# Start-up of a two-layer depthwise convolution kernel: zeroing spread over engines, filter stores split, second-layer filter preparation moved into the first iteration

A Trainium2 kernel in raw Bass, reviewed for correctness before it was run.

## The reference

~~~python
import numpy as np
import jax
import jax.numpy as jnp
def _softmax(x, axis=-1):
    return jax.nn.softmax(x, axis=axis)
def _gelu(x):
    return jax.nn.gelu(x, approximate=True)
def _silu(x):
    return jax.nn.silu(x)
def _sigmoid(x):
    return jax.nn.sigmoid(x)
def _layernorm(x, axis=-1, eps=1e-05):
    m = jnp.mean(x, axis=axis, keepdims=True)
    v = jnp.var(x, axis=axis, keepdims=True)
    return (x - m) / jnp.sqrt(v + eps)
def _scatter_add(tgt, idx, src, axis=0):
    return tgt.at[idx].add(src)
def _segment_sum(src, seg, n):
    return jax.ops.segment_sum(src, seg, n)
kernel_name = 'mk_conv_preact_d2_conv_nchw384_r2_940166'
def setup_inputs(seed: int=0):
    np.random.seed(seed)
    _w = jnp.asarray
    def _rec_inputs():
        import jax
        import jax.numpy as jnp
        _gk = jax.random.key(seed)
        x = -0.0001476 + 0.9999 * jax.random.normal(jax.random.fold_in(_gk, 1), (32, 192, 56, 56), jnp.float32)
        return x
    x = _rec_inputs()
    def _L0_conv_setup():
        import jax, jax.numpy as jnp
        import numpy as np
        DIM = 192
        KERNEL = 31
        PAD = KERNEL // 2
        key = jax.random.key(seed)
        k1, k2 = jax.random.split(key)
        x = jax.random.normal(k1, (32, DIM, 56, 56), dtype=jnp.float32)
        weight = jax.random.normal(k2, (DIM, 1, KERNEL, KERNEL), dtype=jnp.float32)
        bias_term = jnp.zeros((DIM,), dtype=jnp.float32)
        return {'x': x, 'weight': weight, 'bias_term': bias_term}
    _L0_conv_all = _L0_conv_setup()
    _L0_conv_in = {k: v for k, v in _L0_conv_all.items() if k in ('weight', 'bias_term')}
    del _L0_conv_all
    def _L1_conv_setup():
        import jax, jax.numpy as jnp
        import numpy as np
        from jax import lax
        PLANES = 192
        N_POINTS = 4
        KERNEL_SIZE = 11
        INIT_RADIUS = 2.0 * (2.0 / KERNEL_SIZE)
        def _make_kernels(weight_coord, radius, weights):
            K = KERNEL_SIZE
            lin = jnp.linspace(-1.0, 1.0, K)
            gy, gx = jnp.meshgrid(lin, lin, indexing='ij')
            kernel_coord = jnp.stack([gy, gx], axis=0).reshape(2, K * K)
            diff = weight_coord[:, :, None, :] - kernel_coord.T[None, None, :, :]
            diff = jnp.transpose(diff, (0, 1, 3, 2)).reshape(1, N_POINTS, 2, K, K)
            d = jax.nn.relu(1.0 - jnp.abs(diff).sum(axis=2) / radius)
            kernels = jnp.matmul(weights, d.reshape(1, N_POINTS, K * K)).reshape(PLANES, K, K)
            kernels = jnp.flip(jnp.transpose(kernels, (0, 2, 1)), axis=1)
            return kernels
        key = jax.random.key(seed)
        k1, k2, k3 = jax.random.split(key, 3)
        x = jax.random.normal(k1, (16, PLANES, 32, 32), dtype=jnp.float32)
        weight_coord = jnp.clip(0.2 * jax.random.normal(k2, (1, N_POINTS, 2), dtype=jnp.float32), -1.0, 1.0)
        radius = jnp.full((1, N_POINTS, 1, 1), INIT_RADIUS, dtype=jnp.float32)
        weights = 0.02 * jax.random.normal(k3, (1, PLANES, N_POINTS), dtype=jnp.float32)
        return {'x': x, 'weight_coord': weight_coord, 'radius': radius, 'weights': weights}
    _L1_conv_all = _L1_conv_setup()
    _L1_conv_in = {k: v for k, v in _L1_conv_all.items() if k in ('weight_coord', 'radius', 'weights')}
    del _L1_conv_all
    return {'x': x, 'L0_conv_weight': _L0_conv_in['weight'], 'L0_conv_bias_term': _L0_conv_in['bias_term'], 'L1_conv_weight_coord': _L1_conv_in['weight_coord'], 'L1_conv_radius': _L1_conv_in['radius'], 'L1_conv_weights': _L1_conv_in['weights']}
def reference(x, L0_conv_weight, L0_conv_bias_term, L1_conv_weight_coord, L1_conv_radius, L1_conv_weights):
    import jax
    import jax.numpy as jnp
    def _L0_conv_ref(x, weight, bias_term):
        import jax, jax.numpy as jnp
        import numpy as np
        DIM = 192
        KERNEL = 31
        PAD = KERNEL // 2
        out = jax.lax.conv_general_dilated(x, weight, window_strides=(1, 1), padding=[(PAD, PAD), (PAD, PAD)], dimension_numbers=('NCHW', 'OIHW', 'NCHW'), feature_group_count=DIM)
        return out + bias_term[None, :, None, None]
    def _L1_conv_ref(x, weight_coord, radius, weights):
        import jax, jax.numpy as jnp
        import numpy as np
        from jax import lax
        PLANES = 192
        N_POINTS = 4
        KERNEL_SIZE = 11
        INIT_RADIUS = 2.0 * (2.0 / KERNEL_SIZE)
        def _make_kernels(weight_coord, radius, weights):
            K = KERNEL_SIZE
            lin = jnp.linspace(-1.0, 1.0, K)
            gy, gx = jnp.meshgrid(lin, lin, indexing='ij')
            kernel_coord = jnp.stack([gy, gx], axis=0).reshape(2, K * K)
            diff = weight_coord[:, :, None, :] - kernel_coord.T[None, None, :, :]
            diff = jnp.transpose(diff, (0, 1, 3, 2)).reshape(1, N_POINTS, 2, K, K)
            d = jax.nn.relu(1.0 - jnp.abs(diff).sum(axis=2) / radius)
            kernels = jnp.matmul(weights, d.reshape(1, N_POINTS, K * K)).reshape(PLANES, K, K)
            kernels = jnp.flip(jnp.transpose(kernels, (0, 2, 1)), axis=1)
            return kernels
        kernels = _make_kernels(weight_coord, radius, weights)
        pad = KERNEL_SIZE // 2
        out = lax.conv_general_dilated(x, kernels[:, None, :, :], window_strides=(1, 1), padding=[(pad, pad), (pad, pad)], dimension_numbers=('NCHW', 'OIHW', 'NCHW'), feature_group_count=PLANES)
        return out
    def _gn(v, G=32, eps=1e-05):
        B_, C_, H_, W_ = v.shape
        g = v.reshape(B_, G, C_ // G, H_, W_)
        m = jnp.mean(g, axis=(2, 3, 4), keepdims=True)
        s = jnp.var(g, axis=(2, 3, 4), keepdims=True)
        return ((g - m) / jnp.sqrt(s + eps)).reshape(v.shape)
    def _ln_c(v, eps=1e-06):
        m = jnp.mean(v, axis=1, keepdims=True)
        s = jnp.var(v, axis=1, keepdims=True)
        return (v - m) / jnp.sqrt(s + eps)
    def _ln_t(v, eps=1e-05):
        m = jnp.mean(v, axis=-1, keepdims=True)
        s = jnp.var(v, axis=-1, keepdims=True)
        return (v - m) / jnp.sqrt(s + eps)
    def _to_tokens(v):
        B_, C_, H_, W_ = v.shape
        return v.reshape(B_, C_, H_ * W_).transpose(0, 2, 1)
    def _from_tokens(t, like):
        B_, C_, H_, W_ = like.shape
        return t.transpose(0, 2, 1).reshape(B_, C_, H_, W_)
    x = x + _L0_conv_ref(_gn(x), L0_conv_weight, L0_conv_bias_term)
    x = x + _L1_conv_ref(_gn(x), L1_conv_weight_coord, L1_conv_radius, L1_conv_weights)
    return x
_drawn_inputs = setup_inputs
def setup_inputs(seed=0):
    import zlib
    import numpy as np
    out = dict(_drawn_inputs(seed))
    spreads = {'L0_conv_bias_term': (0.0, 2.0), 'L1_conv_radius': (0.3636363744735718, 0.6)}
    factors = {'L1_conv_weight_coord': 43.915, 'L1_conv_weights': 30.854}
    for name, (base, spread) in spreads.items():
        noise = np.random.default_rng([zlib.crc32(name.encode()), seed]).standard_normal(out[name].shape)
        drawn = base * np.exp(spread * noise) if base else spread * noise
        out[name] = jnp.asarray(drawn.astype(out[name].dtype))
    for name, factor in factors.items():
        out[name] = (out[name] * factor).astype(out[name].dtype)
    return out
~~~

## The kernel before

This version passed the check below.

~~~python
from contextlib import ExitStack
import concourse.bass as bass
from concourse import mybir
ALU = mybir.AluOpType
ACT = mybir.ActivationFunctionType
AX_X = mybir.AxisListType.X
F32 = mybir.dt.float32
F32R = mybir.dt.float32r
P = 128
B, C, H, W = 32, 192, 56, 56
GROUPS = 32
CG = C // GROUPS
BANDS = 4
HB = 16
HB_LAST = H - (BANDS - 1) * HB
RUN = HB * W
HALF = RUN // 2
HALVES = H * W // HALF
M = 2 * H
JW = W // 2
N = JW * B
BANK = 512
JH = JW // 2
N_OP = (2 * JH + JH + 1) * B
CP = 96
CT = C // CP
K1, K2 = 31, 11
POINTS = 4
EPS = 1e-5
X_RING = 4
H_RING = 3
P_RING = 2
T_RING = 2
AHEAD = 2
SLOTS = 2 * CG
NORM_STEPS = 24
class Filter:
    def __init__(self, K):
        self.K = K
        self.pad = K // 2
        self.top = (self.pad + 1) // 2
        self.D = 2 * self.top + 1
        near = range(-self.top - 1, self.top + 1)
        self.evens = [m for m in near if abs(2 * m) <= self.top]
        self.odds = [m for m in near if abs(2 * m + 1) <= self.top]
        self.sums = [m for m in near if m in self.evens or m in self.odds]
        self.base = 2 * self.sums[0]
        self.width = 2 * len(self.sums)
        self.L = self.D + len(self.sums)
        self.half = 2 * self.L
        self.row = 2 * self.half
        self.block = H * self.row
        self.windows = []
        for q in range(BANDS):
            first, last = HB * q, min(H, HB * q + HB) - 1
            self.windows.append((max(0, first - self.pad), min(H - 1, last + self.pad) + 1))
        self.margin = HB - 1
        self.rows = K + 2 * self.margin
        self.padded = self.rows * self.row
        self.pitch = (self.rows - self.margin) * self.row
    def taps(self, parity_in, parity_out):
        column = (parity_in - parity_out + self.pad) % 2
        shift = (column - parity_in + parity_out - self.pad) // 2
        return column, shift - self.base, len(range(column, self.K, 2))
    def products(self):
        return [
            (0, 0, JH, JH + 1, [(m, 2 * m + self.top) for m in self.evens]),
            (JH, 0, JH, JH, [(m, 2 * m + 1 + self.top) for m in self.odds]),
            (2 * JH, -1, JH + 1, JH, [(m, self.D + m - self.sums[0]) for m in self.sums]),
        ]
def job(i, s):
    if isinstance(i, int) and i == 0:
        return s
    if isinstance(i, int) and i == GROUPS:
        return SLOTS * i - SLOTS + s
    return i * SLOTS + (s - CG)
def slots(i):
    if isinstance(i, int) and i == 0:
        return range(CG)
    if isinstance(i, int) and i == GROUPS:
        return range(CG, SLOTS)
    return range(SLOTS)
def ring(i, s, size):
    return job(i if isinstance(i, int) else 1, s) % size
def later(i, s, k):
    s += k
    if isinstance(i, int) and i == 0:
        return (i, s) if s < CG else (1, s - CG)
    if s < SLOTS:
        return i, s
    if isinstance(i, int) and i == GROUPS:
        return None
    if isinstance(i, int) and i == GROUPS - 1:
        return GROUPS, s - SLOTS + CG
    return i + 1, s - SLOTS
def positive(value):
    return not isinstance(value, int) or value > 0
def conv_norm_kernel(nc, x, weight1, bias, coord, radius, weight2, out):
    f1, f2 = Filter(K1), Filter(K2)
    with ExitStack() as ctx:
        def sb(name, shape, dt=F32):
            return ctx.enter_context(nc.sbuf_tensor(name, shape, dt))
        def sem(name):
            return ctx.enter_context(nc.semaphore(name))
        raw = sb("raw", [P, X_RING, CG * RUN])
        scratch = sb("scratch", [P, RUN])
        xt = sb("xt", [P, B + N + B])
        xs = sb("xs", [P, (JH + 1) * B])
        x_hi = sb("x_hi", [P, H_RING, N_OP], F32R)
        x_lo = sb("x_lo", [P, H_RING, N_OP], F32R)
        p0 = sb("p0", [P, (JH + 1) * B])
        p1 = sb("p1", [P, JH * B])
        yt = sb("yt", [P, N])
        toep1 = sb("toep1", [P, T_RING, f1.block], F32R)
        toep2 = sb("toep2", [P, T_RING, f2.block], F32R)
        bias_all = sb("bias_all", [P, C])
        part1 = sb("part1", [P, 2, CG, 6])
        part2 = sb("part2", [P, 2, CG, 6])
        norm1 = sb("norm1", [P, 2])
        norm2 = sb("norm2", [P, 2])
        agg = sb("agg", [P, 2, 2])
        halves = sb("halves", [B, 2, HALVES])
        halves_tmp = sb("halves_tmp", [B, 2, HALVES])
        small = sb("small", [B, 8])
        w2_src = sb("w2_src", [CP, CT, POINTS])
        coord_all = sb("coord_all", [CP, POINTS * 2])
        radius_all = sb("radius_all", [CP, POINTS])
        lin = sb("lin", [CP, 2, K2])
        dist = sb("dist", [CP, 2, K2])
        dist_raw = sb("dist_raw", [CP, 2, K2])
        hat = sb("hat", [CP, K2 * K2])
        taps2 = sb("taps2", [CP, CT, K2 * K2])
        acc = ctx.enter_context(nc.psum_tensor("acc", [P, P_RING, 3, BANK], F32))
        padded1 = nc.dram_tensor("padded1", [C, 2, f1.padded], F32)
        padded2 = nc.dram_tensor("padded2", [C, 2, f2.padded], F32)
        x_landed = sem("x_landed")
        w_landed = sem("w_landed")
        params_landed = sem("params_landed")
        toep1_landed = [sem(f"toep1_landed{k}") for k in range(T_RING)]
        toep2_landed = [sem(f"toep2_landed{k}") for k in range(T_RING)]
        bufs_zeroed = sem("bufs_zeroed")
        toep_zeroed = sem("toep_zeroed")
        taps_chain = sem("taps_chain")
        taps_laid = sem("taps_laid")
        w_hi_ready = sem("w_hi_ready")
        w_lo_ready = sem("w_lo_ready")
        padded_stored = sem("padded_stored")
        parts1_ready = sem("parts1_ready")
        parts2_ready = sem("parts2_ready")
        norm_chain = sem("norm_chain")
        var_ready = sem("var_ready")
        std_ready = sem("std_ready")
        xn_ready = sem("xn_ready")
        xt_ready = sem("xt_ready")
        xs_ready = sem("xs_ready")
        hi_ready = sem("hi_ready")
        lo_ready = sem("lo_ready")
        lo_sums_ready = sem("lo_sums_ready")
        conv_done = sem("conv_done")
        p01_done = sem("p01_done")
        p01_copied = sem("p01_copied")
        even_ready = sem("even_ready")
        odd_rest_ready = sem("odd_rest_ready")
        odd_ready = sem("odd_ready")
        y_ready = sem("y_ready")
        residual_added = sem("residual_added")
        out_stored = sem("out_stored")
        x_dram = x.rearrange("b (g c) h w -> b g c (h w)", c=CG)
        out_dram = out.rearrange("b (g c) h w -> b g c (h w)", c=CG)
        spare = raw[0:CP, 1:X_RING, :].rearrange("p g n -> p (g n)")
        area_size = f1.pitch + f1.padded
        area = spare[:, 0:area_size]
        w1_src = spare[:, area_size:area_size + CT * K1 * K1].rearrange("p (t n) -> p t n", t=CT)
        work_start = area_size + CT * K1 * K1
        work_size = K1 * 2 * f1.width
        def work(f, e):
            start = work_start + e * work_size
            return spare[:, start:start + f.K * 2 * f.width].rearrange("p (k o d) -> p k o d", o=2, d=f.width)
        def work_sums(f):
            start = work_start + 2 * work_size
            return spare[:, start:start + f.K * f.width].rearrange("p (k o d) -> p k o d", o=2, d=f.width // 2)
        def padded(f, place):
            return area[:, place * f.pitch:place * f.pitch + f.padded]
        def padded_rows(f, place, part):
            rows = padded(f, place).rearrange("p (r o e m) -> p r o e m", o=2, e=2, m=f.L)
            return rows[:, f.margin:f.margin + f.K, :, part, :]
        STAGES = [[(f1, 0, 0)], [(f1, 1, 0)], [(f2, 0, 0), (f2, 1, 2)]]
        LAID = [2 * sum(len(x) for x in STAGES[:k + 1]) for k in range(len(STAGES))]
        def x0_x1(tile):
            return tile.rearrange("p (j s b) -> p s j b", s=2, b=B)
        def apart(tile):
            return tile[:, 0:N].rearrange("p (s j b) -> p s j b", s=2, b=B)
        def raw_channel(g, c):
            return raw[:, g % X_RING, c * RUN:(c + 1) * RUN]
        def band_rows(q):
            return HB if q < BANDS - 1 else HB_LAST
        def raw_band(g, q, c0, c1):
            return raw[B * q:B * q + B, g % X_RING, c0 * RUN:c1 * RUN].rearrange(
                "p (c n) -> p c n", n=RUN)[:, :, 0:band_rows(q) * W]
        def dram_band(images, g, q, c0, c1):
            return images[:, g, c0:c1, q * RUN:q * RUN + band_rows(q) * W]
        def blocks(tile):
            return tile.rearrange("p (h j e) -> p j h e", h=HB, e=2)
        block = ctx.enter_context(nc.Block())
        @block.sync
        def _(sp):
            def load_x(g):
                for q in range(BANDS):
                    sp.dma_start(raw_band(g, q, 0, CG), dram_band(x_dram, g, q, 0, CG)).then_inc(x_landed, 16)
            def load_toeplitz(m, place, f, padded, toep, landed):
                for q in range(BANDS):
                    (lo, hi), rows = f.windows[q], band_rows(q)
                    first = HB - rows
                    src = bass.AP(padded, m * (2 * f.padded) + (lo - HB * q + f.pad + first) * f.row,
                                  [[f.row, rows], [f.padded, 2], [1, (hi - lo) * f.row]])
                    sp.dma_start(toep[2 * (HB * q + first):2 * HB * (q + 1), place, lo * f.row:hi * f.row].bitcast(F32), src
                                 ).then_inc(landed[place], 16)
            def load_toeplitz1(m, place):
                load_toeplitz(m, place, f1, padded1, toep1, toep1_landed)
            def load_toeplitz2(m, place):
                load_toeplitz(m, place, f2, padded2, toep2, toep2_landed)
            def store(g, c0, c1):
                for q in range(BANDS):
                    sp.dma_start(dram_band(out_dram, g, q, c0, c1), raw_band(g, q, c0, c1)).then_inc(out_stored, 16)
            sp.dma_start(w1_src, weight1.rearrange("(t p) o h w -> p t (o h w)", p=CP)).then_inc(w_landed, 16)
            load_x(0)
            sp.dma_start(w2_src[:], weight2.rearrange("o (t p) n -> p t (o n)", p=CP)).then_inc(params_landed, 16)
            sp.dma_start(coord_all[:], coord.rearrange("o n e -> o (n e)").to_broadcast([CP, POINTS * 2])).then_inc(params_landed, 16)
            sp.dma_start(radius_all[:], radius.rearrange("o n a b -> o (n a b)").to_broadcast([CP, POINTS])).then_inc(params_landed, 16)
            sp.dma_start(bias_all[:], bias.rearrange("(o c) -> o c", o=1).to_broadcast([P, C])).then_inc(params_landed, 16)
            def store_filters(k):
                sp.wait_ge(w_lo_ready, 2 * LAID[k])
                for f, t, place in STAGES[k]:
                    target = padded1 if f is f1 else padded2
                    for e in range(2):
                        sp.dma_start(target[t * CP:(t + 1) * CP, e, :], padded(f, place + e)).then_inc(padded_stored, 16)
                sp.wait_ge(padded_stored, 16 * LAID[k])
            store_filters(0)
            sp.wait_ge(toep_zeroed, 2)
            for m in range(T_RING):
                load_toeplitz1(m, m)
            def iteration(i):
                for s in slots(i):
                    n = job(i, s)
                    if positive(n):
                        sp.wait_ge(conv_done, n)
                    if 1 <= s <= CG and not (isinstance(i, int) and (i == GROUPS or i * CG + s + 1 >= C)):
                        load_toeplitz1(i * CG + (s + 1), (s + 1) % T_RING)
                    if isinstance(i, int) and i == 0 and s in (1, 2):
                        store_filters(s)
                        if s == 2:
                            sp.wait_ge(x_landed, 16 * BANDS)
                            load_x(1)
                            for m in range(T_RING):
                                load_toeplitz2(m, m)
                            continue
                    if s == 0 and isinstance(i, int) and i == 1:
                        load_toeplitz1(CG + 1, 1)
                    if s == 0 and not (isinstance(i, int) and i < 2):
                        load_toeplitz2(i * CG - (CG - 1), 1)
                    if s > CG and not (isinstance(i, int) and (i - 1) * CG + s - CG + 1 >= C):
                        load_toeplitz2(i * CG + (s - 2 * CG + 1), (s - CG + 1) % T_RING)
                    if s == 1 and not (isinstance(i, int) and i < 2):
                        sp.wait_ge(residual_added, job(i, 0))
                        store(i - 2, CG // 2, CG)
                    if s == (4 if isinstance(i, int) and i == 0 else 2) and not (isinstance(i, int) and i + 2 >= GROUPS):
                        if positive(i - 1):
                            sp.wait_ge(out_stored, (i - 1) * (16 * BANDS * 2))
                        sp.wait_ge(x_landed, (i + 2) * (16 * BANDS))
                        load_x(i + 2)
                    if s == SLOTS - 2:
                        sp.wait_ge(residual_added, job(i, s - 2) + 1)
                        store(i - 1, 0, CG // 2)
            iteration(0)
            iteration(1)
            with sp.Fori(2, GROUPS - 2) as i:
                iteration(i)
            iteration(GROUPS - 2)
            iteration(GROUPS - 1)
            sp.wait_ge(conv_done, job(GROUPS, CG))
            sp.wait_ge(residual_added, job(GROUPS, CG))
            store(GROUPS - 2, CG // 2, CG)
            load_toeplitz2(C - CG + 1, 1)
            iteration(GROUPS)
            sp.wait_ge(residual_added, SLOTS * GROUPS)
            store(GROUPS - 1, CG // 2, CG)
            sp.wait_ge(out_stored, 16 * BANDS * 2 * GROUPS)
        @block.gpsimd
        def _(pool):
            nc.gpsimd.memset(toep1[:].bitcast(F32), 0.0).then_inc(toep_zeroed, 1)
            nc.gpsimd.memset(toep2[:].bitcast(F32), 0.0).then_inc(toep_zeroed, 1)
            def combine(i, s):
                n = job(i, s)
                pool.wait_ge(p01_copied, n * 2 + 2)
                if positive(n):
                    pool.wait_ge(y_ready, n)
                nc.gpsimd.tensor_tensor(x0_x1(yt[:])[:, 0], p0[:, 0:JH * B].rearrange("p (j b) -> p j b", b=B),
                                        p1[:].rearrange("p (j b) -> p j b", b=B), ALU.add).then_inc(even_ready, 1)
                pool.wait_ge(even_ready, n + 1)
                nc.gpsimd.tensor_tensor(p1[:], p0[:, B:(JH + 1) * B], p1[:], ALU.add).then_inc(odd_rest_ready, 1)
            def add_pairs(i, s):
                n = job(i, s)
                pool.wait_ge(xt_ready, n + 1)
                if positive(n):
                    pool.wait_ge(lo_sums_ready, n)
                pairs = xt[:].rearrange("p (j s b) -> p s j b", s=2, b=B)
                nc.gpsimd.tensor_tensor(xs[:].rearrange("p (j b) -> p j b", b=B), pairs[:, 0], pairs[:, 1], ALU.add
                                        ).then_inc(xs_ready, 1)
            def low_sums(i, s):
                n = job(i, s)
                h = ring(i, s, H_RING)
                pool.wait_ge(hi_ready, n * 2 + 2)
                nc.gpsimd.tensor_tensor(x_lo[:, h, N:N_OP], xs[:], x_hi[:, h, N:N_OP].bitcast(F32), ALU.subtract
                                        ).then_inc(lo_sums_ready, 1)
            for s in range(AHEAD):
                add_pairs(0, s)
                low_sums(0, s)
            def iteration(i):
                for s in slots(i):
                    combine(i, s)
                    after = later(i, s, AHEAD)
                    if after:
                        add_pairs(*after)
                        low_sums(*after)
            iteration(0)
            with pool.Fori(1, GROUPS - 1) as i:
                iteration(i)
            iteration(GROUPS - 1)
            iteration(GROUPS)
        @block.scalar
        def _(act):
            def high_part(i, s):
                n = job(i, s)
                act.wait_ge(xt_ready, n + 1)
                if positive(n - (H_RING - 1)):
                    act.wait_ge(conv_done, n - (H_RING - 1))
                h = ring(i, s, H_RING)
                nc.scalar.activation(apart(x_hi[:, h, :]), x0_x1(xt[:, B:B + N]), ACT.Copy).then_inc(hi_ready, 1)
                act.wait_ge(xs_ready, n + 1)
                nc.scalar.activation(x_hi[:, h, N:N_OP], xs[:], ACT.Copy).then_inc(hi_ready, 1)
            def copy_products(i, s):
                n = job(i, s)
                act.wait_ge(p01_done, n + 1)
                if positive(n):
                    act.wait_ge(odd_ready, n)
                acc_n = acc[:, ring(i, s, P_RING)]
                nc.scalar.activation(p0[:], acc_n[:, 0, 0:(JH + 1) * B], ACT.Copy).then_inc(p01_copied, 1)
                nc.scalar.activation(p1[:], acc_n[:, 1, 0:JH * B], ACT.Copy).then_inc(p01_copied, 1)
            def root(f):
                act.wait_ge(var_ready, f + 1)
                nc.scalar.activation(small[:, 5:6], small[:, 4:5], ACT.Sqrt).then_inc(std_ready, 1)
            def filters_high(k):
                done = LAID[k] - 2 * len(STAGES[k])
                if k > 0:
                    act.wait_ge(padded_stored, 16 * done)
                for f, t, place in STAGES[k]:
                    for e in range(2):
                        done += 1
                        act.wait_ge(taps_laid, done)
                        dst = padded_rows(f, place + e, 0).bitcast(F32R)
                        first = -f.top - f.base
                        nc.scalar.activation(dst[:, :, :, 0:f.D], work(f, e)[:, :, :, first:first + f.D], ACT.Copy
                                             ).then_inc(w_hi_ready, 1)
                        nc.scalar.activation(dst[:, :, :, f.D:f.L], work_sums(f), ACT.Copy).then_inc(w_hi_ready, 1)
            filters_high(0)
            root(0)
            for s in range(AHEAD):
                high_part(0, s)
            def iteration(i):
                peeled = isinstance(i, int)
                for s in slots(i):
                    if s == 0 and not (peeled and i == 0):
                        root(i * 2)
                    if s == CG - 1 and not (peeled and (i == 0 or i == GROUPS - 1)):
                        root(i * 2 + 1)
                    copy_products(i, s)
                    after = later(i, s, AHEAD)
                    if after:
                        high_part(*after)
                    if peeled and i == 0 and s == CG - 1 - AHEAD:
                        root(1)
                    if peeled and i == GROUPS - 1 and s == SLOTS - 1 - AHEAD:
                        root(2 * GROUPS - 1)
                    if peeled and i == 0 and s in (0, 1):
                        filters_high(s + 1)
            iteration(0)
            with act.Fori(1, GROUPS - 1) as i:
                iteration(i)
            iteration(GROUPS - 1)
            iteration(GROUPS)
        @block.vector
        def _(dve):
            def normalisation(f, g, parts, parts_ready, norm):
                done = [0]
                def link(ins):
                    done[0] += 1
                    ins.then_inc(norm_chain, 1)
                def settle():
                    dve.wait_ge(norm_chain, f * NORM_STEPS + done[0])
                dve.wait_ge(parts_ready, (g + 1) * (2 * CG))
                nc.vector.memset(small[:, 1:2], 0.0)
                link(nc.vector.bn_aggr(agg[:, 0, :], parts[:, 0].rearrange("p c k -> p (c k)")))
                link(nc.vector.bn_aggr(agg[0:B * (BANDS - 1), 1, :],
                                       parts[0:B * (BANDS - 1), 1].rearrange("p c k -> p (c k)")))
                settle()
                for k in range(HALVES):
                    q = k // 2
                    link(nc.vector.tensor_copy(halves[:, :, k], agg[B * q:B * q + B, k % 2, :]))
                settle()
                link(nc.vector.tensor_reduce(small[:, 0:1], halves[:, 0, :], AX_X, ALU.add))
                settle()
                link(nc.vector.tensor_scalar(small[:, 6:7], small[:, 0:1], 1.0 / HALVES, None, ALU.mult))
                settle()
                link(nc.vector.tensor_scalar(halves_tmp[:, 0, :], halves[:, 0, :], small[:, 6:7], None, ALU.subtract))
                settle()
                link(nc.vector.tensor_tensor(halves_tmp[:, 1, :], halves_tmp[:, 0, :], halves_tmp[:, 0, :], ALU.mult))
                settle()
                link(nc.vector.tensor_tensor(halves_tmp[:, 0, :], halves_tmp[:, 1, :], halves[:, 1, :], ALU.add))
                settle()
                link(nc.vector.tensor_reduce(small[:, 3:4], halves_tmp[:, 0, :], AX_X, ALU.add))
                settle()
                nc.vector.tensor_scalar(small[:, 4:5], small[:, 3:4], 1.0 / HALVES, EPS, ALU.mult, ALU.add).then_inc(var_ready, 1)
                dve.wait_ge(std_ready, f + 1)
                link(nc.vector.reciprocal(small[:, 7:8], small[:, 5:6]))
                settle()
                link(nc.vector.tensor_tensor(small[:, 0:1], small[:, 7:8], small[:, 7:8], ALU.mult))
                settle()
                link(nc.vector.tensor_tensor(small[:, 3:4], small[:, 0:1], small[:, 4:5], ALU.mult))
                settle()
                link(nc.vector.tensor_scalar(small[:, 0:1], small[:, 3:4], -0.5, 1.5, ALU.mult, ALU.add))
                settle()
                link(nc.vector.tensor_tensor(small[:, 7:8], small[:, 7:8], small[:, 0:1], ALU.mult))
                settle()
                for q in range(BANDS):
                    link(nc.vector.tensor_copy(norm[B * q:B * q + B, :], small[:, 6:8]))
                settle()
                assert done[0] == NORM_STEPS
            def statistics(parts, parts_ready, g, c):
                for k in range(2):
                    held = P if k == 0 else B * (BANDS - 1)
                    nc.vector.bn_stats(parts[0:held, k, c, :], raw_channel(g, c)[0:held, k * HALF:(k + 1) * HALF]
                                       ).then_inc(parts_ready, 1)
            def prepare(i, s):
                n = job(i, s)
                g, c = (i, s) if s < CG else (i - 1, s - CG)
                norm = norm1 if s < CG else norm2
                if positive(n):
                    dve.wait_ge(xt_ready, n)
                if positive(n - AHEAD):
                    dve.wait_ge(residual_added, n - AHEAD)
                nc.vector.tensor_scalar(scratch[:], raw_channel(g, c), norm[:, 0:1], norm[:, 1:2],
                                        ALU.subtract, ALU.mult).then_inc(xn_ready, 1)
                dve.wait_ge(xn_ready, n + 1)
                if positive(n):
                    dve.wait_ge(lo_ready, n)
                    dve.wait_ge(xs_ready, n)
                nc.vector.transpose(xt[:, B:B + N].rearrange("p (j b) -> p j b", b=B),
                                    blocks(scratch[:])[:, :, ::-1, :]).then_inc(xt_ready, 1)
            def low_part(i, s):
                n = job(i, s)
                h = ring(i, s, H_RING)
                dve.wait_ge(hi_ready, n * 2 + 1)
                nc.vector.tensor_tensor(apart(x_lo[:, h, :]), x0_x1(xt[:, B:B + N]),
                                        apart(x_hi[:, h, :].bitcast(F32)), ALU.subtract).then_inc(lo_ready, 1)
            def finish(i, s, prepared):
                n = job(i, s)
                g, c = (i, s) if s < CG else (i - 1, s - CG)
                dve.wait_ge(conv_done, n + 1)
                dve.wait_ge(odd_rest_ready, n + 1)
                nc.vector.tensor_tensor(x0_x1(yt[:])[:, 1],
                                        acc[:, ring(i, s, P_RING), 2, 0:JH * B].rearrange("p (j b) -> p j b", b=B),
                                        p1[:].rearrange("p (j b) -> p j b", b=B), ALU.subtract).then_inc(odd_ready, 1)
                dve.wait_ge(odd_ready, n + 1)
                dve.wait_ge(xt_ready, prepared)
                if positive(n):
                    dve.wait_ge(residual_added, n)
                nc.vector.transpose(blocks(scratch[:]), yt[:].rearrange("p (j b) -> p j b", b=B)).then_inc(y_ready, 1)
                dve.wait_ge(y_ready, n + 1)
                if s < CG:
                    nc.vector.scalar_tensor_tensor(raw_channel(g, c), scratch[:], bias_all[:, bass.ds(g * CG + c, 1)],
                                                   raw_channel(g, c), ALU.add, ALU.add).then_inc(residual_added, 1)
                else:
                    nc.vector.tensor_tensor(raw_channel(g, c), scratch[:], raw_channel(g, c), ALU.add
                                            ).then_inc(residual_added, 1)
            nc.vector.memset(area, 0.0).then_inc(bufs_zeroed, 1)
            nc.vector.memset(spare[:, work_start:work_start + 2 * work_size], 0.0).then_inc(bufs_zeroed, 1)
            nc.vector.memset(xt[:, 0:B], 0.0).then_inc(bufs_zeroed, 1)
            nc.vector.memset(xt[:, B + N:], 0.0).then_inc(bufs_zeroed, 1)
            nc.vector.memset(raw[B * (BANDS - 1):P].rearrange("p g (c n) -> p (g c) n", n=RUN)[:, :, HALF:RUN], 0.0
                             ).then_inc(bufs_zeroed, 1)
            nc.vector.memset(acc[B * (BANDS - 1):P], 0.0).then_inc(bufs_zeroed, 1)
            dve.wait_ge(bufs_zeroed, 6)
            steps = [0]
            def step(ins):
                steps[0] += 1
                ins.then_inc(taps_chain, 1)
                dve.wait_ge(taps_chain, steps[0])
            def taps_11x11():
                for k in range(K2):
                    at = -1.0 + 2.0 * k / (K2 - 1)
                    nc.vector.memset(lin[:, 0, k:k + 1], at)
                    step(nc.vector.memset(lin[:, 1, K2 - 1 - k:K2 - k], at))
                dve.wait_ge(params_landed, 16 * 4)
                step(nc.vector.reciprocal(radius_all[:], radius_all[:]))
                for p in range(POINTS):
                    for axis in range(2):
                        step(nc.vector.tensor_scalar(dist_raw[:, axis, :], lin[:, axis, :],
                                                     coord_all[:, 2 * p + axis:2 * p + axis + 1], None, ALU.subtract))
                    step(nc.vector.scalar_tensor_tensor(dist[:], dist_raw[:], -1.0, dist_raw[:], ALU.mult, ALU.max))
                    grid = hat[:].rearrange("p (h w) -> p h w", w=K2)
                    step(nc.vector.tensor_tensor(grid, dist[:, 0, :].unsqueeze(1).to_broadcast([CP, K2, K2]),
                                                 dist[:, 1, :].unsqueeze(2).to_broadcast([CP, K2, K2]), ALU.add))
                    step(nc.vector.tensor_scalar(hat[:], hat[:], radius_all[:, p:p + 1], -1.0, ALU.mult, ALU.mult))
                    step(nc.vector.tensor_scalar(hat[:], hat[:], 1.0, 0.0, ALU.add, ALU.max))
                    for t in range(CT):
                        if p == 0:
                            step(nc.vector.tensor_scalar(taps2[:, t, :], hat[:], w2_src[:, t, p:p + 1], None, ALU.mult))
                        else:
                            step(nc.vector.scalar_tensor_tensor(taps2[:, t, :], hat[:], w2_src[:, t, p:p + 1], taps2[:, t, :],
                                                                ALU.mult, ALU.add))
            def filters_low(k):
                done = LAID[k] - 2 * len(STAGES[k])
                if k > 0:
                    dve.wait_ge(padded_stored, 16 * done)
                if k == 2:
                    step(nc.vector.memset(area[:, 0:3 * f2.pitch + f2.padded], 0.0))
                    step(nc.vector.memset(spare[:, work_start:work_start + 2 * work_size], 0.0))
                for f, t, place in STAGES[k]:
                    taps = (w1_src if f is f1 else taps2)[:, t, :].rearrange("p (h w) -> p h w", w=f.K)
                    for e in range(2):
                        done += 1
                        for o in range(2):
                            column, first, count = f.taps(e, o)
                            step(nc.vector.tensor_copy(work(f, e)[:, :, o, first:first + count],
                                                       taps[:, ::-1, column:column + 2 * count - 1:2]))
                        pairs = work(f, e).rearrange("p k o (m s) -> p k o s m", s=2)
                        for o in range(2):
                            step(nc.vector.tensor_tensor(work_sums(f)[:, :, o, :], pairs[:, :, o, 0, :],
                                                         pairs[:, :, o, 1, :], ALU.add))
                        nc.vector.memset(small[:, 2:3], 0.0).then_inc(taps_laid, 1)
                        dve.wait_ge(w_hi_ready, 2 * done)
                        low, high = padded_rows(f, place + e, 1).bitcast(F32R), padded_rows(f, place + e, 0)
                        first = -f.top - f.base
                        nc.vector.tensor_tensor(low[:, :, :, 0:f.D], work(f, e)[:, :, :, first:first + f.D],
                                                high[:, :, :, 0:f.D], ALU.subtract).then_inc(w_lo_ready, 1)
                        nc.vector.tensor_tensor(low[:, :, :, f.D:f.L], work_sums(f), high[:, :, :, f.D:f.L], ALU.subtract
                                                ).then_inc(w_lo_ready, 1)
                        dve.wait_ge(w_lo_ready, 2 * done)
            dve.wait_ge(w_landed, 16)
            filters_low(0)
            dve.wait_ge(x_landed, 16 * BANDS)
            for c in range(CG):
                statistics(part1, parts1_ready, 0, c)
            normalisation(0, 0, part1, parts1_ready, norm1)
            for s in range(AHEAD):
                prepare(0, s)
                low_part(0, s)
            taps_11x11()
            def iteration(i):
                peeled = isinstance(i, int)
                for s in slots(i):
                    after = later(i, s, AHEAD)
                    if s == 0 and not (peeled and (i == 0 or i >= GROUPS - 1)):
                        dve.wait_ge(x_landed, (i + 2) * (16 * BANDS))
                    if after:
                        prepare(*after)
                    if s == 0 and not (peeled and i == 0):
                        normalisation(i * 2, i - 1, part2, parts2_ready, norm2)
                    if peeled and i == 0:
                        if s == CG - 1 - AHEAD:
                            dve.wait_ge(x_landed, 16 * BANDS * 2)
                            for c in range(CG):
                                statistics(part1, parts1_ready, 1, c)
                            normalisation(1, 1, part1, parts1_ready, norm1)
                    elif not (peeled and i >= GROUPS - 1):
                        if s < CG:
                            statistics(part1, parts1_ready, i + 1, s)
                        if s == CG - 1:
                            normalisation(i * 2 + 1, i + 1, part1, parts1_ready, norm1)
                    if peeled and i == GROUPS - 1 and s == SLOTS - 1 - AHEAD:
                        normalisation(2 * GROUPS - 1, i, part2, parts2_ready, norm2)
                    n = job(i, s)
                    finish(i, s, min(n + 1 + AHEAD, SLOTS * GROUPS) if isinstance(n, int) else n + (1 + AHEAD))
                    if s < CG:
                        dve.wait_ge(residual_added, job(i, s) + 1)
                    if after:
                        low_part(*after)
                    if s < CG:
                        statistics(part2, parts2_ready, i, s)
                    if peeled and i == 0 and s in (0, 1):
                        filters_low(s + 1)
            iteration(0)
            with dve.Fori(1, GROUPS - 1) as i:
                iteration(i)
            iteration(GROUPS - 1)
            iteration(GROUPS)
        @block.tensor
        def _(pe):
            def toeplitz(toep, f, place, part, k):
                return bass.AP(toep, place * f.block + part * f.L + k, [[T_RING * f.block, P], [f.half, M]])
            def convolve(i, s, f, toep, place):
                h, p = ring(i, s, H_RING), ring(i, s, P_RING)
                for bank, (start, j_in, n_in, n_out, matrices) in enumerate(f.products()):
                    if bank == 2:
                        pe.wait_ge(lo_sums_ready, job(i, s) + 1)
                    matrices = sorted(matrices, key=lambda x: abs(x[0]))
                    for m, k in matrices:
                        j0, j1 = max(0, j_in - m), min(n_out, j_in + n_in - m)
                        dst = acc[0:M, p, bank, j0 * B:j1 * B]
                        cols = slice((start + j0 + m - j_in) * B, (start + j1 + m - j_in) * B)
                        for part, src in ((0, x_hi), (0, x_lo), (1, x_hi)):
                            last = nc.tensor.matmul(dst, toeplitz(toep, f, place, part, k), src[:, h, cols],
                                                    start=(m == 0 and part == 0 and src is x_hi),
                                                    stop=(m == matrices[-1][0] and part == 1), skip_group_check=True)
                    if bank == 1:
                        last.then_inc(p01_done, 1)
                return last
            def iteration(i):
                for s in slots(i):
                    n = job(i, s)
                    pe.wait_ge(lo_ready, n + 1)
                    if positive(n + 1 - P_RING):
                        pe.wait_ge(odd_ready, n + 1 - P_RING)
                    if s < CG:
                        pe.wait_ge(toep1_landed[s % T_RING], i * (16 * BANDS * CG // T_RING) + 16 * BANDS * (s // T_RING + 1))
                        last = convolve(i, s, f1, toep1, s % T_RING)
                    else:
                        c = s - CG
                        pe.wait_ge(toep2_landed[c % T_RING],
                                   (i - 1) * (16 * BANDS * CG // T_RING) + 16 * BANDS * (c // T_RING + 1))
                        last = convolve(i, s, f2, toep2, c % T_RING)
                    last.then_inc(conv_done, 1)
            iteration(0)
            with pe.Fori(1, GROUPS - 1) as i:
                iteration(i)
            iteration(GROUPS - 1)
            iteration(GROUPS)
_INS = ["x", "L0_conv_weight", "L0_conv_bias_term", "L1_conv_weight_coord", "L1_conv_radius", "L1_conv_weights"]
def kernel(**inputs):
    import numpy as _np
    import concourse.bacc as _bacc
    from concourse.bass_utils import run_bass_kernel_spmd as _run
    nc = _bacc.Bacc("TRN2", target_bir_lowering=False, num_devices=1)
    arrays, args = {}, []
    for name in _INS:
        a = _np.ascontiguousarray(inputs[name])
        arrays[f"in_{name}_dram"] = a
        args.append(nc.dram_tensor(f"in_{name}_dram", a.shape, mybir.dt.from_np(a.dtype), kind="ExternalInput").ap())
    out = nc.dram_tensor("out_0_dram", (B, C, H, W), F32, kind="ExternalOutput").ap()
    conv_norm_kernel(nc, *args, out)
    r = _run(nc, [arrays], core_ids=[0])
    return r.results[0]["out_0_dram"]
~~~

## The change

The change shortens the path to the first convolution. Pool takes half of the filter-area zeroing and the missing rows of the last band. The PSUM memset moves behind the first filter stage, and only the six filters of group 0 must be in DRAM before the first Toeplitz loads. The 11x11 taps are built after job 1 and laid out after job 2, in a part of the area outside raw slot 1, so that `load_x(1)` can run beside that work.

~~~diff
--- before.py
+++ after.py
@@ -138,8 +138,11 @@
         params_landed = sem("params_landed")
         toep1_landed = [sem(f"toep1_landed{k}") for k in range(T_RING)]
         toep2_landed = [sem(f"toep2_landed{k}") for k in range(T_RING)]
         bufs_zeroed = sem("bufs_zeroed")
+        area_zeroed = sem("area_zeroed")
+        acc_zeroed = sem("acc_zeroed")
+        last_band_zeroed = sem("last_band_zeroed")
         toep_zeroed = sem("toep_zeroed")
         taps_chain = sem("taps_chain")
         taps_laid = sem("taps_laid")
         w_hi_ready = sem("w_hi_ready")
@@ -179,14 +182,16 @@
         def work_sums(f):
             start = work_start + 2 * work_size
             return spare[:, start:start + f.K * f.width].rearrange("p (k o d) -> p k o d", o=2, d=f.width // 2)
         def padded(f, place):
-            return area[:, place * f.pitch:place * f.pitch + f.padded]
+            start = 0 if f is f1 else area_size - (3 * f2.pitch + f2.padded)
+            return area[:, start + place * f.pitch:start + place * f.pitch + f.padded]
         def padded_rows(f, place, part):
             rows = padded(f, place).rearrange("p (r o e m) -> p r o e m", o=2, e=2, m=f.L)
             return rows[:, f.margin:f.margin + f.K, :, part, :]
         STAGES = [[(f1, 0, 0)], [(f1, 1, 0)], [(f2, 0, 0), (f2, 1, 2)]]
         LAID = [2 * sum(len(x) for x in STAGES[:k + 1]) for k in range(len(STAGES))]
+        STORED = [2 + x for x in LAID]
         def x0_x1(tile):
             return tile.rearrange("p (j s b) -> p s j b", s=2, b=B)
         def apart(tile):
             return tile[:, 0:N].rearrange("p (s j b) -> p s j b", s=2, b=B)
@@ -227,34 +232,41 @@
             sp.dma_start(w2_src[:], weight2.rearrange("o (t p) n -> p t (o n)", p=CP)).then_inc(params_landed, 16)
             sp.dma_start(coord_all[:], coord.rearrange("o n e -> o (n e)").to_broadcast([CP, POINTS * 2])).then_inc(params_landed, 16)
             sp.dma_start(radius_all[:], radius.rearrange("o n a b -> o (n a b)").to_broadcast([CP, POINTS])).then_inc(params_landed, 16)
             sp.dma_start(bias_all[:], bias.rearrange("(o c) -> o c", o=1).to_broadcast([P, C])).then_inc(params_landed, 16)
-            def store_filters(k):
+            def store_filters(k, first=0, last=CP):
                 sp.wait_ge(w_lo_ready, 2 * LAID[k])
                 for f, t, place in STAGES[k]:
                     target = padded1 if f is f1 else padded2
                     for e in range(2):
-                        sp.dma_start(target[t * CP:(t + 1) * CP, e, :], padded(f, place + e)).then_inc(padded_stored, 16)
-                sp.wait_ge(padded_stored, 16 * LAID[k])
-            store_filters(0)
+                        sp.dma_start(target[t * CP + first:t * CP + last, e, :], padded(f, place + e)[first:last, :]
+                                     ).then_inc(padded_stored, 16)
+            store_filters(0, 0, CG)
+            sp.wait_ge(padded_stored, 16 * 2)
             sp.wait_ge(toep_zeroed, 2)
             for m in range(T_RING):
                 load_toeplitz1(m, m)
+            store_filters(0, CG, CP)
             def iteration(i):
                 for s in slots(i):
                     n = job(i, s)
                     if positive(n):
                         sp.wait_ge(conv_done, n)
                     if 1 <= s <= CG and not (isinstance(i, int) and (i == GROUPS or i * CG + s + 1 >= C)):
                         load_toeplitz1(i * CG + (s + 1), (s + 1) % T_RING)
-                    if isinstance(i, int) and i == 0 and s in (1, 2):
-                        store_filters(s)
+                    if isinstance(i, int) and i == 0:
+                        if s == 1:
+                            store_filters(1)
                         if s == 2:
+                            sp.wait_ge(padded_stored, 16 * STORED[1])
                             sp.wait_ge(x_landed, 16 * BANDS)
                             load_x(1)
+                        if s == 3:
+                            store_filters(2)
+                        if s == 4:
+                            sp.wait_ge(padded_stored, 16 * STORED[2])
                             for m in range(T_RING):
                                 load_toeplitz2(m, m)
-                            continue
                     if s == 0 and isinstance(i, int) and i == 1:
                         load_toeplitz1(CG + 1, 1)
                     if s == 0 and not (isinstance(i, int) and i < 2):
                         load_toeplitz2(i * CG - (CG - 1), 1)
@@ -286,10 +298,20 @@
             store(GROUPS - 1, CG // 2, CG)
             sp.wait_ge(out_stored, 16 * BANDS * 2 * GROUPS)
         @block.gpsimd
         def _(pool):
+            def zero_last_band(g0, g1):
+                missing = raw[B * (BANDS - 1):P, g0:g1].rearrange("p g (c n) -> p (g c) n", n=RUN)[:, :, HALF:RUN]
+                nc.gpsimd.memset(missing, 0.0).then_inc(last_band_zeroed, 1)
+            nc.gpsimd.memset(area[:, area_size // 2:], 0.0).then_inc(area_zeroed, 1)
+            pool.wait_ge(area_zeroed, 1)
             nc.gpsimd.memset(toep1[:].bitcast(F32), 0.0).then_inc(toep_zeroed, 1)
             nc.gpsimd.memset(toep2[:].bitcast(F32), 0.0).then_inc(toep_zeroed, 1)
+            pool.wait_ge(toep_zeroed, 2)
+            zero_last_band(0, 1)
+            pool.wait_ge(last_band_zeroed, 1)
+            zero_last_band(1, X_RING)
+            pool.wait_ge(last_band_zeroed, 2)
             def combine(i, s):
                 n = job(i, s)
                 pool.wait_ge(p01_copied, n * 2 + 2)
                 if positive(n):
@@ -351,9 +373,11 @@
                 nc.scalar.activation(small[:, 5:6], small[:, 4:5], ACT.Sqrt).then_inc(std_ready, 1)
             def filters_high(k):
                 done = LAID[k] - 2 * len(STAGES[k])
                 if k > 0:
-                    act.wait_ge(padded_stored, 16 * done)
+                    act.wait_ge(padded_stored, 16 * STORED[k - 1])
+                else:
+                    act.wait_ge(area_zeroed, 1)
                 for f, t, place in STAGES[k]:
                     for e in range(2):
                         done += 1
                         act.wait_ge(taps_laid, done)
@@ -380,10 +404,10 @@
                     if peeled and i == 0 and s == CG - 1 - AHEAD:
                         root(1)
                     if peeled and i == GROUPS - 1 and s == SLOTS - 1 - AHEAD:
                         root(2 * GROUPS - 1)
-                    if peeled and i == 0 and s in (0, 1):
-                        filters_high(s + 1)
+                    if peeled and i == 0 and s in (0, 2):
+                        filters_high(s // 2 + 1)
             iteration(0)
             with act.Fori(1, GROUPS - 1) as i:
                 iteration(i)
             iteration(GROUPS - 1)
@@ -481,16 +505,13 @@
                                                    raw_channel(g, c), ALU.add, ALU.add).then_inc(residual_added, 1)
                 else:
                     nc.vector.tensor_tensor(raw_channel(g, c), scratch[:], raw_channel(g, c), ALU.add
                                             ).then_inc(residual_added, 1)
-            nc.vector.memset(area, 0.0).then_inc(bufs_zeroed, 1)
+            nc.vector.memset(area[:, 0:area_size // 2], 0.0).then_inc(bufs_zeroed, 1)
             nc.vector.memset(spare[:, work_start:work_start + 2 * work_size], 0.0).then_inc(bufs_zeroed, 1)
             nc.vector.memset(xt[:, 0:B], 0.0).then_inc(bufs_zeroed, 1)
             nc.vector.memset(xt[:, B + N:], 0.0).then_inc(bufs_zeroed, 1)
-            nc.vector.memset(raw[B * (BANDS - 1):P].rearrange("p g (c n) -> p (g c) n", n=RUN)[:, :, HALF:RUN], 0.0
-                             ).then_inc(bufs_zeroed, 1)
-            nc.vector.memset(acc[B * (BANDS - 1):P], 0.0).then_inc(bufs_zeroed, 1)
-            dve.wait_ge(bufs_zeroed, 6)
+            dve.wait_ge(bufs_zeroed, 4)
             steps = [0]
             def step(ins):
                 steps[0] += 1
                 ins.then_inc(taps_chain, 1)
@@ -520,11 +541,11 @@
                                                                 ALU.mult, ALU.add))
             def filters_low(k):
                 done = LAID[k] - 2 * len(STAGES[k])
                 if k > 0:
-                    dve.wait_ge(padded_stored, 16 * done)
+                    dve.wait_ge(padded_stored, 16 * STORED[k - 1])
                 if k == 2:
-                    step(nc.vector.memset(area[:, 0:3 * f2.pitch + f2.padded], 0.0))
+                    step(nc.vector.memset(area[:, area_size - (3 * f2.pitch + f2.padded):], 0.0))
                     step(nc.vector.memset(spare[:, work_start:work_start + 2 * work_size], 0.0))
                 for f, t, place in STAGES[k]:
                     taps = (w1_src if f is f1 else taps2)[:, t, :].rearrange("p (h w) -> p h w", w=f.K)
                     for e in range(2):
@@ -547,16 +568,17 @@
                                                 ).then_inc(w_lo_ready, 1)
                         dve.wait_ge(w_lo_ready, 2 * done)
             dve.wait_ge(w_landed, 16)
             filters_low(0)
+            nc.vector.memset(acc[B * (BANDS - 1):P], 0.0).then_inc(acc_zeroed, 1)
             dve.wait_ge(x_landed, 16 * BANDS)
             for c in range(CG):
                 statistics(part1, parts1_ready, 0, c)
             normalisation(0, 0, part1, parts1_ready, norm1)
+            dve.wait_ge(last_band_zeroed, 1)
             for s in range(AHEAD):
                 prepare(0, s)
                 low_part(0, s)
-            taps_11x11()
             def iteration(i):
                 peeled = isinstance(i, int)
                 for s in slots(i):
                     after = later(i, s, AHEAD)
@@ -567,8 +589,9 @@
                     if s == 0 and not (peeled and i == 0):
                         normalisation(i * 2, i - 1, part2, parts2_ready, norm2)
                     if peeled and i == 0:
                         if s == CG - 1 - AHEAD:
+                            dve.wait_ge(last_band_zeroed, 2)
                             dve.wait_ge(x_landed, 16 * BANDS * 2)
                             for c in range(CG):
                                 statistics(part1, parts1_ready, 1, c)
                             normalisation(1, 1, part1, parts1_ready, norm1)
@@ -586,17 +609,20 @@
                     if after:
                         low_part(*after)
                     if s < CG:
                         statistics(part2, parts2_ready, i, s)
-                    if peeled and i == 0 and s in (0, 1):
-                        filters_low(s + 1)
+                    if peeled and i == 0 and s in (0, 2):
+                        filters_low(s // 2 + 1)
+                    if peeled and i == 0 and s == 1:
+                        taps_11x11()
             iteration(0)
             with dve.Fori(1, GROUPS - 1) as i:
                 iteration(i)
             iteration(GROUPS - 1)
             iteration(GROUPS)
         @block.tensor
         def _(pe):
+            pe.wait_ge(acc_zeroed, 1)
             def toeplitz(toep, f, place, part, k):
                 return bass.AP(toep, place * f.block + part * f.L + k, [[T_RING * f.block, P], [f.half, M]])
             def convolve(i, s, f, toep, place):
                 h, p = ring(i, s, H_RING), ring(i, s, P_RING)
~~~

## The check

The check is the build for the chip, then a run in the instruction-level simulator with its race detector on. The run must end, and the outputs must be finite and agree with the reference within bounds. The ways it can end:

A. it passes
B. a data race: two accesses to the same memory (SBUF, PSUM or DRAM) that nothing orders, a PSUM bank conflict among them
C. a semaphore race: a wait that different increments can meet, or an increment or clear that is not ordered with a wait and can change what the wait sees
D. deadlock or hang: instructions wait on each other for ever, whether the build finds the cycle, the simulator stops, or the run times out
E. NaN or inf turns up in an output or on the way
F. wrong values: finite, but they differ from the reference by more than the check allows
G. a read of memory that was never written or still holds another tile's data, or an access out of bounds
H. the build refuses the kernel: no space, an operand or instruction that the hardware rules do not allow, or a check of the builder such as low-precision accumulation
I. the chip stops the program with an error

## The review, before the run

**Area layout.** `area_size` is 4784 + 6344 = 11128 and the 11x11 stage needs 3·1144 + 1804 = 5236, so it now occupies spare columns 5892 to 11128. Raw slot 1 is spare 0 to 5376, so `load_x(1)` at s = 2 does not touch it. `load_x(2)` does overlap it, but is issued at s = 4 after `sp.wait_ge(padded_stored, 16 * STORED[2])`. Safe.

**Area zeroing.** DVE clears columns 0 to 5564 and Pool the rest.
- The scalar engine waits for `area_zeroed` before its first write.
- DVE writes low parts only after `w_hi_ready`, and sync stores after `w_lo_ready`. Both are therefore transitively behind Pool's memset. Safe.

**padded_stored.** LAID is [2, 4, 8] and STORED is [4, 6, 10]. Stage 0 issues 2 + 2 DMAs, stage 1 two, stage 2 four.
- The wait for 32 happens with only two DMAs issued.
- The waits for 64 and 96 on DVE and scalar precede, through `w_lo_ready`, the next stage's stores.
- No wait can be met by a wrong mix of increments.

**Filters in DRAM.** The early loads read channels 0 and 1, and then 2 to 5, from the rows stored first. Channel 6 is loaded at s = 5, after the wait for 96. The rows still being stored, 6 to 95 and, from s = 1, 96 to 191, are disjoint from those read. Safe.

**Last band.** Pool clears partitions 96 to 127, columns HALF to RUN. The x DMAs write the other columns, and statistics skip these. `prepare(0, 0)` follows `last_band_zeroed` 1, and group 1 follows 2. Safe.

**acc.** `pe.wait_ge(acc_zeroed, 1)` orders the memset before every matmul. Scalar and DVE read acc after `p01_done` or `conv_done`. Safe.

**Progress.**
- Sync at s = 1 needs `w_lo_ready` 8, from DVE and scalar at s = 0.
- At s = 3 it needs 16, from their s = 2.
- `load_x(1)` at s = 2 feeds DVE's wait at s = 3.
- `root(1)` follows the last `high_part` that it needs.
- The `step` counter follows emission order. No cycle found.

**params_landed and bias_all: the least trustworthy place.** Four DMAs on sync raise `params_landed`, and the last of them fills `bias_all`. The only wait on that semaphore in the kernel is `dve.wait_ge(params_landed, 16 * 4)` inside `taps_11x11`.

Before the change `taps_11x11()` ran ahead of `iteration(0)`, so that wait also covered `bias_all`. Now it runs under `if peeled and i == 0 and s == 1`, after that slot's `finish`.

`finish(0, 0)` and `finish(0, 1)` both execute `scalar_tensor_tensor(raw_channel(g, c), scratch[:], bias_all[:, bass.ds(g * CG + c, 1)], ...)` first. They read columns 0 and 1 of `bias_all` while nothing orders them after the DMA's write.

Looking for a substitute order:
- `x_landed` 64 counts the four x DMAs only.
- `conv_done` leads back to `toep1_landed` and `padded_stored`, which are later DMAs from the same issuing engine.
- Sync itself never waits on `params_landed`.

The Trainium skill's "DMA: Bandwidth & Descriptors" says that completions are not FIFO per issuing engine, and that only the full increment shows a DMA's data has landed. A later DMA's semaphore is therefore no substitute. From job 2 on the wait has been passed, so two reads are exposed.

In simulated time the small broadcast probably lands long before job 0 finishes, so the values and finiteness would likely be right. A detector that follows ordering should still report the pair. The remaining doubt is whether it treats one queue's DMAs as ordered. The code's own wait on `x_landed` before each further `load_x` suggests that it does not.

**Numerics and build.** The arithmetic is unchanged. The new memsets use ordinary strided views on partitions 0 to 95 and 96 to 127 of SBUF.

Chances: A 0.08, B 0.84, C 0.02, D 0.02, E 0.01, F 0.01, G 0.01, H 0.01, I 0.00

Forecast: B

## The result

The version passed the check.

## An earlier try

An earlier version of this change failed with a data race:

~~~text
RaceCondition: Serialization hazard (Pool instruction with Q7 core 6 writing SBUF partitions 96-111 then Pool instruction with Q7 core 0 writing SBUF partitions 96-111): the earlier instruction is Pool instruction #7 and engine Pool is only synchronized with Pool instructions through #4 when the current instruction issues; two Q7 cores both reading, or both writing, the same 16 SBUF partitions at the same time can corrupt data and hang the Pool engine (seen on trn2 hardware). Make the Pool engine wait for the earlier instruction's completion before it issues the current one.
Earlier instruction:
I-794 :  PL Memset out=[dt.float32@toep2_set:[[4928, 128], [1, 4928]]] mode=Const constant=0  update:S[toep_zeroed]++1
Current instruction:
I-795 :  PL Memset out=[dt.float32@raw_set+2064832:[[21504, 32], [896, 6], [1, 448]]] mode=Const constant=0  update:S[last_band_zeroed]++1
~~~

From that version to this one:

~~~diff
--- before.py
+++ after.py
@@ -303,10 +303,14 @@
                 missing = raw[B * (BANDS - 1):P, g0:g1].rearrange("p g (c n) -> p (g c) n", n=RUN)[:, :, HALF:RUN]
                 nc.gpsimd.memset(missing, 0.0).then_inc(last_band_zeroed, 1)
             nc.gpsimd.memset(area[:, area_size // 2:], 0.0).then_inc(area_zeroed, 1)
+            pool.wait_ge(area_zeroed, 1)
             nc.gpsimd.memset(toep1[:].bitcast(F32), 0.0).then_inc(toep_zeroed, 1)
             nc.gpsimd.memset(toep2[:].bitcast(F32), 0.0).then_inc(toep_zeroed, 1)
+            pool.wait_ge(toep_zeroed, 2)
             zero_last_band(0, 1)
+            pool.wait_ge(last_band_zeroed, 1)
             zero_last_band(1, X_RING)
+            pool.wait_ge(last_band_zeroed, 2)
             def combine(i, s):
                 n = job(i, s)
                 pool.wait_ge(p01_copied, n * 2 + 2)
~~~

## Which parts matter

Each of these was run through the same check:

- the change without its part at lines 249 to 355 (from `if isinstance(i, int) and i == 0 and s in (1, 2):`) of the kernel before: read memory that it had not written, or went out of bounds ("RuntimeError: Attempt to read data for sbuf tensor raw (id: 6) accessed memory that's partially uninitialized")
- the change without its part at lines 384 to 492 (from `if peeled and i == 0 and s in (0, 1):`) of the kernel before: failed with a data race ("RaceCondition: Single-core race (core 0) / WRITE(raw) without proper synchronization with prior op WRITE(raw) which is Pool instruction #5, but this WRITE is only synchronized with Pool instructions through #4. / Prior Instruction I-792 :  PL Memset out=[dt.float32@raw_set+10940:[[21504, 96], [1, 5564]]] mode=Const constant=0  update:S[area_zeroed]++1")
- the change without its part at lines 524 to 555 (from `dve.wait_ge(padded_stored, 16 * done)`) of the kernel before: failed with a data race ("RaceCondition: Single-core race (core 0) / READ(raw) without proper synchronization with prior op WRITE(raw) which is Pool instruction #8, but this READ is only synchronized with Pool instructions through #5. / Prior Instruction I-797 :  PL Memset wait:S[toep_zeroed]>=2 out=[dt.float32@raw_set+2064832:[[21504, 32], [896, 6], [1, 448]]] mode=Const constant=0  update:S[last_band_zeroed]++1")

## Why

**`bias_all`, the pair the review forecast.** The read in `finish(0, 0)` now comes before the only `params_landed` wait, and the run reported no race. An order does exist, through later DMAs of the same queue.
- Before the read, DVE executes `dve.wait_ge(conv_done, n + 1)`. For job 0, PE first waits for `toep1_landed[0]` to reach 64, which is all four band loads.
- Those loads are issued on sync after the `bias_all` DMA. For bands 0 to 2 the source's slowest dimension is `rows` = 16 and the destination has 32 partitions. The `bias_all` copy has 128 on both sides.
- The Trainium skill's "DMA: Bandwidth & Descriptors" takes the largest k up to 16 that divides both sizes, which gives 16 engines for each of these DMAs. It also says that a completion increment lands only after every earlier write of its engine.
- So a full count from a later load on 16 engines covers the earlier copy on all 16.

Had every load that job 0 waits for used few engines, as band 3 does with `rows` = 8, this argument would fail (not run). The run does not show by which rule the detector accepted the pair.

**Pool after Pool.** The earlier try failed between the `toep2` memset, which covers 128 partitions, and `zero_last_band(0, 1)`, which starts at partition 96. Different Q7 cores then write partitions 96-111. `pool.wait_ge(toep_zeroed, 2)` now stands between them. The wait for `last_band_zeroed` 2 should do the same ahead of the first `add_pairs`. Which of the other added waits are needed was not run.

**Shared zeroing of the area.** DVE clears columns 0 to 5564 and Pool the rest. With the part at lines 384 to 492 left out, DVE again clears the whole area, and the tool reported a write unordered with Pool's memset `raw_set+10940:[[21504, 96], [1, 5564]]`. With lines 249 to 355 left out, Pool's zeroing of `raw` disappears and `raw` was read partly uninitialized. A likely first reader is the filter store, since `padded(f1, 0)` reaches column 6344. In the passing version scalar waits for `area_zeroed`, and DVE and sync follow through `w_hi_ready` and `w_lo_ready`.

**Missing rows of the last band.** `prepare` reads all of `RUN` in every channel, so Pool's memset must come first. `dve.wait_ge(last_band_zeroed, 1)` orders this for group 0. With lines 524 to 555 left out, which contain that line, DVE read `raw` synchronised only through Pool instruction #5, while the memset was #8. For group 1 the wait for 2 stands at s = 3, and `prepare(1, 0)` comes at s = 4.

**`load_x(1)` beside the second layer's filters.** Raw slot 1 is spare columns 0 to 5376. The second layer's filters now start at 11128 - 5236 = 5892. At the old start of 0 the load and the filter writes would have shared columns with nothing to order them (not run). The first-layer stores that read slot 1 are covered by `sp.wait_ge(padded_stored, 16 * STORED[1])`, and `load_x(2)` by the wait for `STORED[2]`.

**`padded_stored`.** The DMAs number 2, 2, 2 and 4, so the totals are 32, 64, 96 and 160. Each later stage is issued only after `w_lo_ready`, which DVE raises after it has passed the previous total. No increment of a later stage can meet an earlier wait. Channels 0 to 5 are read after 32, and channel 6 after 96.

**`acc`.** `pe.wait_ge(acc_zeroed, 1)` precedes every matmul. A run without this line alone is not shown.

## On a chip

The order of `bias_all` on a chip rests on a rule of the Trainium skill's "DMA: Bandwidth & Descriptors": the completion increment of a later DMA on 16 engines follows all earlier writes of those engines. That the emitted instructions carry the dimensions counted here, and so run on 16 engines, comes from reading the code; nothing shown tests it on a chip.

## The review in hindsight

The forecast was B and the version passed. The step that went wrong is "A later DMA's semaphore is therefore no substitute." The review had already found the chain from `conv_done` back to `toep1_landed`, but dropped it without counting engines. The page it cited excludes a later DMA on one engine as proof of an earlier one on 16. It does not exclude a later one on 16. `[[f.row, rows], [f.padded, 2], [1, (hi - lo) * f.row]]` with `rows` = 16, against 32 destination partitions, would have shown 16 engines.

The support drawn from "wait on `x_landed` before each further `load_x`" was weak. That wait can serve to keep one load's increments from meeting another's wait, and it says nothing about data order.

The area columns, the `padded_stored` totals, the last band and the progress argument were right. The review did not examine the waits between Pool's own memsets, although the earlier try failed exactly there.

## What to carry to other kernels

When a semaphore wait moves later, list everything it covered and look for another path to each early reader. If that path runs through a later DMA of the same queue, count the engines of both DMAs before accepting or rejecting it; a completion wait of the DMA's own is plainer. When work moves to Pool, make Pool wait for an earlier instruction's completion before it issues one that starts on a different partition but shares some, where both read or both write the shared partitions, as the earlier try shows for two writes. When zeroing is divided between engines, each reader and writer needs an order with every engine whose part it touches.
